# A change to a kernel

A Trainium2 kernel in raw Bass. Each change is traced through the code before it is run; then its result is given, and at the end why.

## The inputs

From the reference program:

~~~python
kernel_name = 'mk_flamingo_gated_d4_seqx_r8_4c2d30'
~~~

The reference program's inputs, by name, type and shape:

~~~text
x: float32 [16, 56, 256]
ctx_512: float32 [16, 1500, 64]
g_xattn: float32 [4]
g_ffn: float32 [4]
L0_xattn_Wq: float32 [256, 256]
L0_xattn_Wkv_expand: float32 [512, 64]
L0_xattn_Wout: float32 [256, 256]
L0_ffn_router_weight: float32 [64, 256]
L0_ffn_router_bias: float32 [64]
L0_ffn_expert_bias: float32 [64, 256]
L1_xattn_Wq: float32 [2048, 256]
L1_xattn_w_kc_q: float32 [16, 128, 192]
L1_xattn_w_kc_kv: float32 [16, 128, 64]
L1_xattn_W_qr: float32 [16, 192, 64]
L1_xattn_W_kr: float32 [16, 64, 64]
L1_xattn_Wo: float32 [256, 2048]
L1_ffn_w_gate: float32 [1024, 256]
L1_ffn_w_up: float32 [1024, 256]
L1_ffn_w_down: float32 [256, 1024]
L2_xattn_Wq: float32 [2048, 256]
L2_xattn_w_kc_q: float32 [16, 128, 192]
L2_xattn_w_kc_kv: float32 [16, 128, 64]
L2_xattn_W_qr: float32 [16, 192, 64]
L2_xattn_W_kr: float32 [16, 64, 64]
L2_xattn_Wo: float32 [256, 2048]
L2_ffn_SU_ug: float32 [256]
L2_ffn_SU_dp: float32 [1024]
L2_ffn_Wscale_ug: float32 [2048]
L2_ffn_Wscale_dp: float32 [256]
L2_ffn_W_up: float32 [1024, 256]
L2_ffn_W_gate: float32 [1024, 256]
L2_ffn_W_down: float32 [256, 1024]
L3_xattn_Wq: float32 [256, 256]
L3_xattn_Wkv_expand: float32 [512, 64]
L3_xattn_Wout: float32 [256, 256]
L3_ffn_router_w: float32 [8, 256]
L3_ffn_w_gate_up: float32 [8, 256, 1024]
L3_ffn_w_down: float32 [8, 512, 256]
L3_ffn_shared_gate_up: float32 [256, 1024]
L3_ffn_shared_down: float32 [512, 256]
~~~

## The kernel

This version passes the check below. Parts that the changes do not touch are left out, as marked.

~~~python
from contextlib import ExitStack
import numpy as np
import concourse.bass as bass
from concourse import mybir
F32 = mybir.dt.float32
F32R = mybir.dt.float32r
BF16 = mybir.dt.bfloat16
ACT = mybir.ActivationFunctionType
ALU = mybir.AluOpType
X = mybir.AxisListType.X
B, S, C = 16, 56, 256
T = B * S
TP = 2 * S
NT = T // TP
HALF = T // 2
CC = C // 128
LK, DC = 1500, 64
NH = 16
HP = NH // 2
HD = C // NH
SK = 64
# ... lines 22 to 64 left out
        self.eng, self.sem, self.n = eng, sem, 0
# ... lines 66 to 76 left out
        self.taken = []
    def place(self, name, shape, dt):
        words = -(-int(np.prod(shape[1:])) * mybir.dt.size(dt) // (4 * self.ROW)) * self.ROW
        at = 0
        for first, n in self.taken:
# ... lines 82 to 87 left out
        self.taken = sorted(self.taken + [(at, words)])
# ... lines 89 to 93 left out
        self.taken = sorted(self.taken + [(at + shift, words) for at, words in taken])
    def free(self, where):
        self.taken.remove(where)
class Alloc:
    def __init__(self, nc, ctx, stage, arena):
        self.nc, self.ctx, self.stage, self.arena = nc, ctx, stage, arena
    def sb(self, name, shape, dt=F32):
        if self.arena is None:
            return self.ctx.enter_context(self.nc.sbuf_tensor(f"{self.stage}_{name}", shape, dt))
        buffer, where = self.arena.place(f"{self.stage}_{name}", shape, dt)
        self.ctx.callback(self.arena.free, where)
        return buffer
    def ps(self, name, shape, dt=F32):
        return self.ctx.enter_context(self.nc.psum_tensor(f"{self.stage}_{name}", shape, dt))
    def sem(self, name):
        s = self.nc.alloc_semaphore(f"{self.stage}_{name}")
        USED.append(s)
        return s
# ... lines 112 to 116 left out
        self.cleared = self.a.sem("cleared")
# ... lines 118 to 124 left out
        for part in self.zeros:
            pool.memset(part, 0.0).then_inc(self.cleared, 1)
    def pad(self, engine):
        for part in self.pads:
# ... lines 129 to 152 left out
def keep_busy(pe, g, to, count):
    for _ in range(count):
        pe.matmul(to, g.ident[:, :], g.ident[:, :], start=True, stop=True)
class Norm:
    GROUPS = ((0, 5), (5, 6), (6, 7), (7, 8))
    def __init__(self, nc, a, g, turned=None, moments=False, split=None, name="ln"):
# ... lines 159 to 164 left out
        self.turned = turned or a.ps(f"{name}_turned", [128, 2, 512])
# ... lines 166 to 168 left out
        self.turned_ready = a.sem(f"{name}_turned_ready")
# ... lines 170 to 248 left out
        g, at = self.g, slice(t, t + 1)
# ... lines 250 to 293 left out
def causal_weights(nc, g, d, layer, magnitudes=False):
# ... lines 295 to 303 left out
def causal_attention(nc, g, d, layer, weights, ahead, later=None, loads=None):
    gate = g.gates[0:TP, layer:layer + 1]
    NP = B // 2
    with ExitStack() as ctx:
# ... lines 308 to 318 left out
        mx = a.sb("mx", [128, 2, NH])
# ... lines 320 to 323 left out
        norm = None if layer else Norm(nc, a, g, turned=ps_b)
# ... lines 325 to 331 left out
        ps_y = a.ps("ps_y", [128, 512])
        zeroed = a.sem("zeroed")
        prod = a.sem("prod")
        taken = a.sem("taken")
# ... lines 336 to 340 left out
        turned = a.sem("turned")
# ... lines 342 to 350 left out
        with nc.Block() as block:
# ... lines 352 to 360 left out
            def _(pool):
# ... lines 362 to 368 left out
                pool.wait_ge(taken, KV)
# ... lines 370 to 378 left out
            def _(pe):
# ... lines 380 to 385 left out
                for c in range(CC):
                    for h in range(2):
                        if n >= 2:
                            pe.wait_ge(taken, n - 1)
# ... lines 390 to 394 left out
                for m in range(CC):
                    for h in range(2):
                        pe.wait_ge(taken, n - 1)
# ... lines 398 to 402 left out
                pe.wait_ge(taken, n)
# ... lines 404 to 422 left out
                def turn_weights(p):
                    pe.wait_ge(weights_ready, p + 1)
                    for j in range(HP):
# ... lines 426 to 429 left out
                        if j % 4 == 3:
                            last.then_inc(turned, 1)
# ... lines 432 to 472 left out
            def _(act):
                def take_keys():
                    for n in range(KV):
                        c, h = n // 2, n % 2
                        act.wait_ge(prod, n + 1)
                        act.copy(kT[:, c, 8 * h:8 * h + 8, :],
                                 ps_a[:, n % 2, :].rearrange("p (b k) -> p b k", k=SK)).then_inc(taken, 1)
# ... lines 480 to 484 left out
                for n in range(KV, KV + QQ):
                    m, h = (n - KV) // 2, n % 2
                    act.wait_ge(prod, n + 1)
                    act.mul(qT[:, m, h * HALF:(h + 1) * HALF], ps_a[:, n % 2, 0:HALF], HD ** -0.5).then_inc(taken, 1)
# ... lines 489 to 499 left out
                def take_weights(p):
                    for h in range(2):
                        act.wait_ge(turned, 2 * p + h + 1)
# ... lines 503 to 506 left out
                def take_output(p):
                    act.wait_ge(o_done, p + 1)
                    act.copy(oT[:, :, p * TP:(p + 1) * TP].rearrange("q c (e s) -> q c e s", e=2),
                             ps_o[:, 0:256].rearrange("q (c e s) -> q c e s", c=2, e=2)[:, :, :, 0:S]).then_inc(o_taken, 1)
# ... lines 511 to 533 left out
            def _(dve):
# ... lines 535 to 537 left out
                def soft(p):
                    u = p % 2
                    dve.wait_ge(scores_done, p + 1)
                    if p >= 3:
                        dve.wait_ge(turned, 2 * p - 4)
# ... lines 543 to 546 left out
                    dve.tensor_tensor(sc[:, p % 3, :, :], scores, mx[:, u, :].unsqueeze(2).to_broadcast([128, NH, SK]),
                                      ALU.subtract).then_inc(shifted, 1)
# ... lines 549 to 582 left out
def top8_ffn(nc, g, weights, later):
    E = 64
    gate = g.gates[0:TP, 4:5]
    with ExitStack() as ctx:
# ... lines 587 to 591 left out
        mx = a.sb("mx", [TP, NT])
# ... lines 593 to 598 left out
        ps_y = a.ps("ps_y", [128, 2, 512])
        ps_z = a.ps("ps_z", [128, 2, 512])
        part = PlainFold(a, later, range(HP // 2), ps_z, ps_y, ps_t)
# ... lines 602 to 605 left out
        turned = a.sem("turned")
# ... lines 607 to 613 left out
        with nc.Block() as block:
# ... lines 615 to 619 left out
            def _(pe):
# ... lines 621 to 627 left out
                pe.wait_ge(part.a_ready, HP // 2)
                keep_busy(pe, g, ps_z[:, 0, 0:128], 8)
                pe.wait_ge(w_ready, 1)
                for t in range(NT):
                    pe.transpose(ps_t[0:E, t // 4, t % 4 * TP:(t % 4 + 1) * TP], e[:, t, :], g.ident[0:TP, 0:TP]).then_inc(turned, 1)
                weights.padded_all(pe)
                pe.wait_ge(wT_padded, 1)
                for t in range(NT):
# ... lines 636 to 640 left out
                    pe.matmul(ps_y[0:TP, t % 2, 0:C], turn[:, t, :], g.xn[:, t, :], start=False, stop=True).then_inc(y_done, 1)
            @block.scalar
            def _(act):
# ... lines 644 to 651 left out
                for half in range(2):
                    act.wait_ge(turned, 4 * half + 4)
                    act.copy(wT[0:E, half, :], ps_t[0:E, half, 0:4 * TP]).then_inc(wT_ready, 1)
            @block.vector
            def _(dve):
# ... lines 657 to 662 left out
                dve.tensor_tensor(e[:, :, :], e[:, :, :], wide(mx[:, :]), ALU.subtract).then_inc(shifted, 1)
# ... lines 664 to 670 left out
                dve.tensor_tensor(top[:, :], top[:, :], mx[:, :], ALU.mult).then_inc(top_ready, 1)
                step(dve.tensor_tensor(e[:, :, :], e[:, :, :], rest[:, :, :], ALU.subtract))
                dve.tensor_tensor(e[:, :, :], e[:, :, :], wide(mx[:, :]), ALU.mult).then_inc(w_ready, 1)
# ... lines 674 to 677 left out
def wait_from(eng, sem, value):
    if not (isinstance(value, int) and value <= 0):
        eng.wait_ge(sem, value)
def latent_outputs(a, norm):
    return dict(ps=norm.turned, folded=a.sem("folded"), taken=a.sem("folded_taken"))
def out_weights_tensor(pe, f, wkv, wo):
    for j in range(HP):
        if j >= 2:
            pe.wait_ge(f["taken"], j - 1)
# ... lines 687 to 690 left out
def out_weights_scalar(act, f, fold):
    for j in range(HP):
        act.wait_ge(f["folded"], j + 1)
        act.copy(fold[:, j, :], f["ps"][:, j % 2, 0:C]).then_inc(f["taken"], 1)
class LatentFirst:
    THIRD = LK // 3
    MAX_ROWS = 32
    def __init__(self, nc, g, d, layer):
        self.d = d
        self.ctx = ExitStack()
# ... lines 701 to 706 stand in the diff
    def place(self):
        a = self.a
        self.ropeT = a.sb("ropeT", [128, 2, LK])
        self.rawT = [a.sb("rawT0", [128, 2, LK])]
        self.kA = [a.sb(f"kA{u}", [128, LK], F32R) for u in range(2)]
        self.kB = [a.sb(f"kB{u}", [128, LK], F32R) for u in range(2)]
        self.high = a.sb("high", [128, LK], F32R)
        self.rope = a.sb("rope", [KP, 2, KT, DC])
# ... lines 715 to 720 stand in the diff
        return self.rawT[p % 2][:, 1, :].bitcast(F32R)
    def load_rows(self, sp, b):
        wait_from(sp, self.val_ready, b - 1)
        sp.dma_start(self.raw[b % 2][:, :, :].rearrange("p t e -> p (t e)"),
                     self.d["ctx"].rearrange("b (p n) -> b p n", p=KP)[b]).then_inc(self.raw_came[b % 2], 16)
    def load_columns(self, sp, b):
        p = b // 2
        if p >= 2:
            sp.wait_ge(self.kA_came[(2 * p - 3) % 3], 48 * ((2 * p - 3) // 3 + 1))
        for to, v, at, n in ((0, 0, 0, DC), (0, 1, DC // 2, DC // 2), (DC // 2, 1, 0, DC // 2)):
            sp.dma_start(self.rawT[p % 2][b % 2 * DC + to:b % 2 * DC + to + n, v, :],
                         self.d["ctx_cols"].rearrange("b (p n) -> b p n", p=DC)[b, at:at + n, :]).then_inc(self.rawT_came[p % 2], 16)
    def store_keys(self, sp, b):
        u, at = b % 3, b % 2 * DC
        sp.wait_ge(self.high_ready, b // 2 + 1)
        sp.dma_start(self.kA[u][0:64, :].bitcast(F32), self.high[at:at + DC, :].bitcast(F32)).then_inc(self.kA_came[u], 16)
        sp.dma_start(self.kB[u][0:64, :].bitcast(F32), self.high[at:at + DC, :].bitcast(F32)).then_inc(self.kA_came[u], 16)
        sp.wait_ge(self.low_ready, b // 2 + 1)
        sp.dma_start(self.kA[u][64:128, :].bitcast(F32), self.low(b // 2)[at:at + DC, :].bitcast(F32)).then_inc(self.kA_came[u], 16)
# ... lines 740 to 748 left out
    def fill(self, pool):
# ... lines 750 to 754 left out
        for u in range(2):
            pool.memset(self.kB[u][64:64 + self.MAX_ROWS, :].bitcast(F32), 1.0).then_inc(self.marked, 1)
        pool.wait_ge(self.marked, 2)
    def rope_product(self, pool, p, m):
        at, x = self.part(m), self.rawT[p % 2]
# ... lines 760 to 764 left out
        at, x = self.part(m), self.rawT[p % 2]
# ... lines 766 to 772 left out
    def low_keys(self, pool, p):
        pool.wait_ge(self.high_ready, p + 1)
        pool.tensor_tensor(self.low(p), self.rawT[p % 2][:, 0, :], self.high[:, :].bitcast(F32), ALU.subtract).then_inc(self.low_ready, 1)
# ... lines 776 to 793 left out
    def high_keys(self, act, p):
        act.wait_ge(self.keys_roped, 3 * p + 3)
        if p:
            act.wait_ge(self.kA_came[(2 * p - 1) % 3], 48 * ((2 * p - 1) // 3 + 1))
            act.wait_ge(self.low_ready, p)
# ... lines 799 to 810 stand in the diff
    return w
class PlainFold:
    IC = DQ // 2
    def __init__(self, a, w, js, ps_z, ps_y, ps_a):
        self.w, self.js, self.ps_z, self.ps_y, self.ps_a = w, js, ps_z, ps_y, ps_a
# ... lines 816 to 865 left out
    def take_z(self, act, i):
# ... lines 867 to 869 left out
        act.copy(self.z[:, i % 2, :, :, :].rearrange("p u e n -> p (u e n)"), self.ps_z[0:self.IC, i % 2, 0:256]).then_inc(self.z_ready, 1)
    def take_y(self, act, i):
# ... lines 872 to 874 left out
        act.copy(self.y[:, i % 2, :, :, :].rearrange("p u e n -> p (u e n)"), self.ps_y[:, i % 2, 0:256]).then_inc(self.y_ready, 1)
# ... lines 876 to 881 left out
def queries_plain(nc, g, d, q, fold, w, first):
    with ExitStack() as ctx:
        a = Alloc(nc, ctx, "q1", g.arena)
        wkv, wo, aw = w.wkv, w.wo, w.a_out
        norm = Norm(nc, a, g, moments=True)
        f = latent_outputs(a, norm)
        first.place()
        ps_z = a.ps("ps_z", [128, 2, 512])
        ps_y = a.ps("ps_y", [128, 2, 512])
# ... lines 891 to 907 stand in the diff
                    rest.tensor_step(pe, n)
                norm.tensor(pe)
# ... lines 910 to 925 stand in the diff
                    rest.scalar_step(act, n)
                    if n == 2:
                        norm.root(act)
# ... lines 929 to 942 stand in the diff
    wkr = d["L2_wkrT"].rearrange("r (j e n) -> r j e n", j=HP, e=2)
    w.wqrT = w.put([128, 2, HP, 2, DQ // 2], *((lambda b, e=e, v=v: b[64 * e:64 * e + 64, v, :, e, :], wqr[:, v, :, e, :])
                                               for e in range(2) for v in range(2)))
    w.wkrT = w.put([128, HP, 2, DC], *((lambda b, e=e: b[64 * e:64 * e + 64, :, e, :], wkr[:, :, e, :]) for e in range(2)))
    w.zeros = [w.wqrT, w.wkrT]
    w.wcq = w.put([128, NH, DQ], (None, d["L2_wcq"].rearrange("k (h i) -> k h i", h=NH)))
    w.wq = w.put([128, NH, C], (None, d["L2_wq"].rearrange("k (h n) -> k h n", h=NH)))
    return w
def queries_roped(nc, g, d, q, fold, w, first):
    LO = DQ // 2
    QUADS = NH // 4
    NU = QUADS * 2 * 3
    BUF = 3
    with ExitStack() as ctx:
# ... lines 957 to 965 left out
        Gl = [nc.alloc_sbuf_tensor_at(f"q2_G_low{k}", [128, CC, 2, 4 * LO], F32R, offset=g.q_at + 4 * T * 2 * (k + 1)) for k in range(QUADS - 1)]
        Gl.append(a.sb("G_low", [128, CC, 2, 4 * LO], F32R))
        ps_g = a.ps("ps_g", [128, 2, 2, 512])
        ps_q = a.ps("ps_q", [128, 2, 2, 512])
        norm = Norm(nc, a, g, turned=ps_q[:, 1, :, :], moments=True, split=(xh, xl))
        with ExitStack() as folding:
            b = Alloc(nc, folding, "q2_out", g.arena)
            wkv = b.sb("wkv", [128, NH, DC])
# ... lines 974 to 979 stand in the diff
        flat = lambda v, e: wqrT[:, v, :, :, :].rearrange("p j e i -> p (j e i)")[:, e]
        with nc.Block() as block:
            @block.sync
            def _(sp):
                sp.dma_start(wkv[:, :, :], d["L2_wkv"].rearrange("k (h n) -> k h n", h=NH)).then_inc(came_o, 16)
                sp.dma_start(wo[:, :, :], d["L2_wo"].rearrange("k (h n) -> k h n", h=NH)).then_inc(came_o, 16)
                sp.dma_start(rope[:, :, :, :], d["rope_q"]).then_inc(came_o, 16)
                sp.wait_ge(z_done, 3 * QUADS)
                sp.wait_ge(g_done, NH)
# ... lines 989 to 994 stand in the diff
                    k, t = n // 3, n % 3
                    if n >= 2:
                        pe.wait_ge(z_ready, n - 1)
                    for v in range(2):
                        to = ps_q[:, 0, n % 2, v * 128:(v + 1) * 128]
# ... lines 1000 to 1015 left out
                pe.wait_ge(f["taken"], HP)
                norm.tensor(pe)
                pe.wait_ge(norm.low_ready, NT)
                pe.wait_ge(z_ready, 3 * QUADS)
                pe.wait_ge(g_low, NH)
# ... lines 1021 to 1032 left out
                def narrow(n):
                    k, group, t = n // 6, n // 3, n % 3
                    if t == 0 and group >= 2:
                        pe.wait_ge(q_taken, 2 * group - 2)
# ... lines 1037 to 1042 left out
                    last.then_inc(q_done, 1)
# ... lines 1044 to 1051 left out
            def _(act):
                for n in range(3 * QUADS):
                    act.wait_ge(z_done, n + 1)
                    act.copy(z[:, n, :, :, :].rearrange("p v e n -> p (v e n)"), ps_q[:, 0, n % 2, 0:256]).then_inc(z_ready, 1)
                norm.root(act)
                for h in range(NH):
                    act.wait_ge(g_done, h + 1)
                    act.copy(G[:, :, :, h * LO:(h + 1) * LO],
# ... lines 1060 to 1062 left out
                for group in range(2 * QUADS):
                    k, h = group // 2, group % 2
                    if group == 5:
                        first.high_keys(act, 0)
# ... lines 1067 to 1072 stand in the diff
                for h in range(NH):
                    if h == 6:
                        norm.scale_all(dve)
                    dve.wait_ge(g_ready, h + 1)
                    dve.tensor_tensor(Gl[h // 4][:, :, :, h % 4 * LO:(h % 4 + 1) * LO],
                                      ps_g[:, h // 2 % 2, h % 2, 0:CC * DQ].rearrange("p (c v n) -> p c v n", c=CC, v=2),
                                      G[:, :, :, h * LO:(h + 1) * LO].bitcast(F32), ALU.subtract).then_inc(g_low, 1)
                norm.low_tiles(dve)
                dve.wait_ge(came_o, 48)
                for n in range(NU):
                    dve.wait_ge(u_done, 2 * n + 2)
                    if n >= BUF:
                        dve.wait_ge(q_done, n - BUF + 1)
# ... lines 1086 to 1091 left out
            def _(pool):
                for n in range(NU):
# ... lines 1094 to 1096 left out
                    if n == 1:
                        pool.wait_ge(f["folded"], HP)
                        first.fill(pool)
                    if 4 <= n < 7:
                        first.rope_product(pool, 0, n - 4)
                    if 7 <= n < 10:
                        first.rope_sum(pool, 0, n - 7)
                    if n == 10:
                        first.turn_rows(pool, 0)
                    if n == 11:
                        first.scale_rows(pool, 0)
                    if n == 12:
# ... lines 1109 to 1114 stand in the diff
    G8 = NH * S
    GH = G8 // 2
    QTL = G8 // 128
    NX = 3 * QTL
    THIRD, MAX_ROWS = n.THIRD, n.MAX_ROWS
    NPAIR = B // 2
    LAST = QTL - 1
    def queries_of(c, r):
        return (c % 2 * GH + (c // 2 * 128 + r)) if c < LAST else r // 64 * GH + LAST * 64
    with ExitStack() as ctx:
        a = Alloc(nc, ctx, f"latent{layer}", g.arena)
        ctx.callback(n.ctx.close)
        n.rawT.append(a.sb("rawT1", [128, 2, LK]))
        n.kA.append(a.sb("kA2", [128, LK], F32R))
        n.kB.append(a.sb("kB2", [128, LK], F32R))
# ... lines 1130 to 1143 stand in the diff
            PIECES = 2 * B
            PIECE = FF * C // (16 * PIECES)
            lanes = [nc.alloc_sbuf_tensor_at(f"latent{layer}_lanes{u}", [48, 1 + PIECE], F32, offset=g.xn_at + 4 * (QTL * 128 + u * (PIECE + 8)))
                     for u in range(2)]
            lanes_came = [a.sem(f"lanes_came{u}") for u in range(2)]
            lanes_summed = a.sem("lanes_summed")
        psW = a.ps("psW", [128, 3, 512])
        psS = a.ps("psS", [128, 2, 2, 512])
# ... lines 1152 to 1162 stand in the diff
        with nc.Block() as block:
            @block.sync
            def _(sp):
                def store_queries(b):
                    u = b % 3
                    sp.wait_ge(qh_ready, b + 1)
                    for e in range(2):
                        for r in range(2):
                            sp.dma_start(qA[u][r * 64:r * 64 + 64, e * GH:(e + 1) * GH].bitcast(F32),
                                         qh[b % 2][e * 64:e * 64 + 64, :].bitcast(F32)).then_inc(qA_came[u], 16)
                def store_low_queries(b):
                    sp.wait_ge(ql_ready, b + 1)
                    wait_from(sp, scores_done, (b - 1) * KT)
                    for e in range(2):
                        sp.dma_start(qB[b % 2][0:64, e * GH:(e + 1) * GH].bitcast(F32),
                                     ql[b % 2][e * 64:e * 64 + 64, :].bitcast(F32)).then_inc(qB_came[b % 2], 16)
# ... lines 1179 to 1188 stand in the diff
                for b in range(B - 1):
                    if magnitudes is not None:
                        load_magnitudes(2 * b)
                        load_magnitudes(2 * b + 1)
                    store_low_queries(b + 1)
# ... lines 1194 to 1205 left out
            def _(pool):
                def low_queries(b):
                    pool.wait_ge(qh_ready, b + 1)
                    if b >= 2:
# ... lines 1210 to 1225 stand in the diff
                    n.turn_rows(pool, b + 1)
                    n.scale_rows(pool, b + 1)
                    wait_from(pool, av_done, b * KT // 2)
# ... lines 1229 to 1231 left out
                    if b + 2 < B:
                        low_queries(b + 2)
# ... lines 1234 to 1237 left out
            def _(pe):
                def score_for_max(b, x, alone=False):
                    u, j, m = b % 3, x // 3, x % 3
                    if x == 0:
                        pe.wait_ge(n.kA_came[u], keys_here(b))
                        pe.wait_ge(qA_came[u], 64 * set_turn(b))
                    wait_from(pe, max_ready, b * NX + x - (5 if alone else 2))
                    pe.matmul((spare if alone and j % 2 else psW)[:, m, 0:THIRD], qA[u][:, j * 128:(j + 1) * 128], kA[u][:, n.part(m)],
                              start=True, stop=True).then_inc(max_scores, 1)
                def turn_maxima(b):
                    pe.wait_ge(maxima_ready, b + 1)
                    pe.transpose(psW[0:MAX_ROWS, 0, 0:128], mx[:, b % 2, :], g.ident[:, :]).then_inc(max_turned, 1)
                def scores(b, t):
                    u = b % 3
                    if t == 0:
                        pe.wait_ge(row_ready, b + 1)
                        pe.wait_ge(n.kA_came[u], keys_here(b))
                        pe.wait_ge(qB_came[b % 2], 32 * (b // 2) + 32)
# ... lines 1256 to 1273 left out
                def turn_output(b):
                    pe.wait_ge(o_ready, b + 1)
                    for c in range(0, LAST, 2):
                        pe.transpose(psW[:, 0, c * 64:c * 64 + 128], osb[:, c:c + 2, :].rearrange("p c n -> p (c n)"), g.ident[:, :])
                    for e in range(2):
# ... lines 1279 to 1288 stand in the diff
                    x = 0
                    for half in range(2):
                        for i in range(ROUND):
                            scores(b, half * ROUND + i)
                            for _ in range(AFTER[half][i] if ahead else 0):
                                if x == sum(AFTER[0]):
                                    wait_from(pe, out_taken, b)
                                score_for_max(b + 1, x)
                                x += 1
                        for i in range(ROUND):
                            attend(b, half * ROUND + i)
                            if i == 0 and half == 0 and b:
                                if ahead:
                                    pe.wait_ge(max_ready, (b + 1) * NX + x)
# ... lines 1303 to 1307 left out
            def _(act):
                def high_queries(b):
                    if b >= 2:
                        act.wait_ge(qA_came[(b - 2) % 3], 64 * set_turn(b - 2))
                        act.wait_ge(ql_ready, b - 1)
                    act.copy(qh[b % 2][:, :].rearrange("p (j s) -> p j s", s=S), q[:, :, b * S:(b + 1) * S]).then_inc(qh_ready, 1)
                def take_output(b):
                    act.wait_ge(out_turned, b + 1)
                    act.copy(q[:, :, b * S:(b + 1) * S], psW[:, 0, 0:GH].rearrange("p (j s) -> p j s", s=S)).then_inc(out_taken, 1)
                def exp(b, t):
# ... lines 1318 to 1324 stand in the diff
                        exp(b, t)
                        if t == ROUND - 1:
                            if b:
                                take_output(b - 1)
                            if b + 2 < B:
                                high_queries(b + 2)
# ... lines 1331 to 1334 left out
            def _(dve):
                def maximum(b, x, alone=False):
                    j, m = x // 3, x % 3
                    bank = (spare if alone and j % 2 else psW)[:, m, :]
                    dve.wait_ge(max_scores, b * NX + x + 1)
                    dve.tensor_reduce(bank[:, THIRD + j:THIRD + j + 1], bank[:, 0:THIRD], mybir.AxisListType.X, ALU.max).then_inc(max_ready, 1)
                def maxima(b, alone=False):
                    dve.wait_ge(max_ready, b * NX + NX)
                    if alone:
                        dve.tensor_reduce(mx[:, b % 2, 1:QTL:2], spare[:, 0:3, THIRD + 1:THIRD + QTL:2].rearrange("p m j -> p j m"),
                                          mybir.AxisListType.X, ALU.max)
                    step = 2 if alone else 1
                    dve.tensor_reduce(mx[:, b % 2, 0:QTL:step], psW[:, 0:3, THIRD:THIRD + QTL:step].rearrange("p m j -> p j m"),
# ... lines 1348 to 1354 stand in the diff
                                      psW[0:MAX_ROWS, 0, 0:128].unsqueeze(1).to_broadcast([MAX_ROWS, QTL, 128]), mask[:, :, :], ALU.mult).then_inc(row_ready, 1)
                def normalise(b):
                    dve.wait_ge(av_done, (b + 1) * KT // 2)
# ... lines 1358 to 1360 left out
                    dve.tensor_tensor(osb[:, :, :], sums[:, :, 0:DC], rec[:, :].unsqueeze(2).to_broadcast([128, QTL, DC]), ALU.mult).then_inc(o_ready, 1)
                def sum_magnitudes(m):
                    dve.wait_ge(lanes_came[m % 2], 16 * (m // 2 + 1))
                    dve.wait_ge(lanes_summed, m + 1)
                    dve.tensor_reduce(lanes[(m + 1) % 2][:, 0:1] if m + 1 < PIECES else magnitudes, lanes[m % 2][:, :], X, ALU.add,
# ... lines 1366 to 1375 stand in the diff
                    if b:
                        normalise(b - 1)
                    if ahead:
                        for x in range(NX):
                            maximum(b + 1, x)
                        maxima(b + 1)
# ... lines 1382 to 1393 left out
        norm = Norm(nc, a, g)
# ... lines 1395 to 1439 left out
def latent_layer(nc, g, d, layer, queries, weights, following, magnitudes=None):
    first = LatentFirst(nc, g, d, layer)
# ... lines 1442 to 1452 left out
        last = eng.tensor_tensor(pick(dst, 1), pick(src, 0), pick(src, 1), ALU.subtract)
# ... lines 1454 to 1457 left out
class TernaryWeights(Weights):
# ... lines 1459 to 1462 left out
        self.part = self.put([48, 3], (None, d["lanes"]))
# ... lines 1464 to 1481 left out
    def early_tensor(self, pe, t, ps):
        if t == 3:
            pe.wait_ge(self.filled, 3)
            pe.wait_ge(self.sums_ready, 1)
            pe.matmul(ps[:, 0:3], self.onesm[0:48, :], self.part[:, :], start=True, stop=True).then_inc(self.summed, 1)
    def early_vector(self, dve, t, ps):
        step = self.step = self.step or Chain(dve, self.chain)
        if t == 2:
            self.wait(dve)
            dve.tensor_scalar(self.part[:, :], self.part[:, :], self.g.magnitudes[:, :], None, ALU.mult).then_inc(self.sums_ready, 1)
# ... lines 1492 to 1506 left out
def ternary_ffn(nc, g, w, ahead):
    NF = FF // 128
    NPX = NT // 2
    with ExitStack() as ctx:
# ... lines 1511 to 1528 left out
        ps_y = a.ps("ps_y", [128, 2, 512])
# ... lines 1530 to 1534 left out
        with nc.Block() as block:
# ... lines 1536 to 1638 left out
            def _(act):
# ... lines 1640 to 1654 left out
                def take_h(t):
# ... lines 1656 to 1658 left out
                    act.copy(hT[:, :, :].rearrange("p (u k) n -> p u (k n)", u=2), ps_t[:, :, 0:4 * TP]).then_inc(hT_ready, 1)
# ... lines 1660 to 1664 left out
                def take_quantised(t):
# ... lines 1666 to 1668 left out
                    act.copy(yqT[:, :, :].rearrange("p k n -> p (k n)"), ps_t[:, 0, :].bitcast(BF16)[:, 0:NF * TP]).then_inc(yqT_ready, 1)
# ... lines 1670 to 1752 left out
class HadamardWeights(Weights):
# ... lines 1754 to 1776 left out
    def early_scalar(self, act, t):
        if 3 <= t < 7:
            v, w, cols = self.cols(t - 3)
            self.wait(act)
            act.copy(self.high[v][:, :, cols], w[:, :, cols]).then_inc(self.w_high, 1)
    def early_vector(self, dve, t, ps):
# ... lines 1783 to 1791 left out
        if 3 <= t < 7:
            v, w, cols = self.cols(t - 3)
            dve.wait_ge(self.w_high, t - 2)
            dve.tensor_tensor(self.low[v][:, :, cols], w[:, :, cols], self.high[v][:, :, cols].bitcast(F32), ALU.subtract).then_inc(self.w_low, 1)
# ... lines 1796 to 1806 left out
        norm = Norm(nc, a, g)
# ... lines 1808 to 1909 left out
    w.before = w.put([TP, TP], (None, d["before"]))
# ... lines 1911 to 1920 left out
def experts_ffn(nc, g, d, weights, out):
    F4 = F3 // 128
    gate = g.gates[0:TP, 7:8]
    with ExitStack() as ctx:
        a = Alloc(nc, ctx, "ffn3", g.arena)
        rw, later, before, numbers, wsgu, wsdn = weights.rw, weights.later, weights.before, weights.numbers, weights.wsgu, weights.wsdn
# ... lines 1927 to 1930 left out
        first = a.sb("first", [TP, NT])
# ... lines 1932 to 2181 left out
def program(nc, d, out):
    USED.clear()
    with ExitStack() as ctx:
# ... lines 2185 to 2187 left out
        g.xn_at = -(-nc.sbuf_base // 32) * 32
        g.xn = a.sb("xn", [TP, NT, C])
        g.xnT_at = -(-nc.sbuf_base // 32) * 32
        g.xnT = a.sb("xnT", [128, CC, T])
# ... lines 2192 to 2197 left out
        with ExitStack() as latent:
# ... lines 2199 to 2221 left out
            first, kept = g.arena.base, list(ahead.a.arena.taken)
            g.arena.ctx.close()
        w, w.a.arena = ahead, g.arena
        g.arena = Arena(nc, "arena3", LAST_WORDS)
# ... lines 2226 to 2235 left out
def layouts(i):
    f = lambda v: np.ascontiguousarray(v)
    r = {"x": f(i["x"].reshape(T, C)), "g_xattn": f(i["g_xattn"].reshape(1, 4)), "g_ffn": f(i["g_ffn"].reshape(1, 4))}
    first = i["ctx_512"][:, :SK].transpose(2, 0, 1)
# ... lines 2240 to 2284 left out
~~~

## The check

Each version is built for the chip and then run in the instruction-level simulator with its race detector on. The run must end, and the outputs must be finite and agree with the reference within bounds. A version can fail by a data race, a semaphore race, a deadlock, NaN or inf, wrong values, a read of memory that it has not written, or a refusal by the build. The simulator fills memory that was never written with NaN and refuses most reads of bytes that still belong to an earlier tile.

## Change 1, to the kernel above

~~~diff
--- before.py
+++ after.py
@@ -701,6 +701,11 @@
         self.a = a = Alloc(nc, self.ctx, f"latent{layer}", g.arena)
         self.raw_came = [a.sem(f"raw_came{u}") for u in range(2)]
         self.rawT_came = [a.sem(f"rawT_came{u}") for u in range(2)]
+        self.qA_came = [a.sem(f"qA_came{u}") for u in range(3)]
+        self.qB_came = [a.sem(f"qB_came{u}") for u in range(2)]
+        self.qh_ready, self.ql_ready, self.max_scores, self.max_ready, self.maxima_ready, self.empty = (
+            a.sem(n) for n in ("qh_ready", "ql_ready", "max_scores", "max_ready", "maxima_ready", "empty"))
+        self.nc, self.g, self.layer, self.maxima_made = nc, g, layer, False
         self.kA_came = [a.sem(f"kA_came{u}") for u in range(3)]
         self.tables, self.tablesT, self.filled, self.marked, self.roped, self.val_ready, self.product, self.keys_roped, self.high_ready, self.low_ready = (
             a.sem(n) for n in ("tables", "tablesT", "filled", "marked", "roped", "val_ready", "product", "keys_roped", "high_ready", "low_ready"))
@@ -715,6 +720,41 @@
         self.raw = [a.sb("raw0", [KP, KT, DC])]
         self.turned_half = a.sb("turned_half", [KP, KT, DC])
         self.val = [a.sb("val0", [KP, KT, DC + 1])]
+    def place_queries(self, beside):
+        GH = HP * S
+        fixed = lambda name, shape, dt, at: self.nc.alloc_sbuf_tensor_at(f"latent{self.layer}_{name}", shape, dt, offset=self.g.xn_at + at)
+        self.qB = fixed("qB0", [128, 2 * GH], F32R, 0)
+        self.qA = self.a.sb("qA0", [128, 2 * GH], F32R)
+        if beside:
+            at = 8 * GH
+            self.qh, self.ql = (fixed(name, [128, GH], F32R, at + 4 * GH * n) for n, name in enumerate(("qh0", "ql0")))
+            self.mx = fixed("mx", [128, 2, self.MAX_ROWS], F32, at + 8 * GH)
+        else:
+            self.qh, self.ql = (self.a.sb(name, [128, GH], F32R) for name in ("qh0", "ql0"))
+            self.mx = self.a.sb("mx", [128, 2, self.MAX_ROWS])
+    def empty_queries(self, pool, norm):
+        pool.wait_ge(norm.turned_ready, NT)
+        pool.memset(self.mx[:, :, :], 0.0).then_inc(self.empty, 1)
+        pool.wait_ge(self.empty, 1)
+        pool.memset(self.qB[64:128, :].bitcast(F32), 0.0).then_inc(self.empty, 1)
+        pool.wait_ge(self.empty, 2)
+    def high_queries(self, act, q):
+        act.copy(self.qh[:, :].rearrange("p (j s) -> p j s", s=S), q[:, :, 0:S]).then_inc(self.qh_ready, 1)
+    def low_queries(self, pool, q):
+        pool.wait_ge(self.qh_ready, 1)
+        pool.tensor_tensor(self.ql[:, :].rearrange("p (j s) -> p j s", s=S), q[:, :, 0:S],
+                           self.qh[:, :].bitcast(F32).rearrange("p (j s) -> p j s", s=S), ALU.subtract).then_inc(self.ql_ready, 1)
+    def store_queries(self, sp):
+        GH = HP * S
+        sp.wait_ge(self.qh_ready, 1)
+        for e in range(2):
+            for r in range(2):
+                sp.dma_start(self.qA[r * 64:r * 64 + 64, e * GH:(e + 1) * GH].bitcast(F32),
+                             self.qh[e * 64:e * 64 + 64, :].bitcast(F32)).then_inc(self.qA_came[0], 16)
+        sp.wait_ge(self.ql_ready, 1)
+        for e in range(2):
+            sp.dma_start(self.qB[0:64, e * GH:(e + 1) * GH].bitcast(F32),
+                         self.ql[e * 64:e * 64 + 64, :].bitcast(F32)).then_inc(self.qB_came[0], 16)
     def part(self, m):
         return slice(m * self.THIRD, (m + 1) * self.THIRD)
     def low(self, p):
@@ -799,12 +839,15 @@
         act.copy(self.high[:, :], self.rawT[p % 2][:, 0, :]).then_inc(self.high_ready, 1)
 def plain_weights(nc, g, d):
     w = Weights(nc, g, "q1_w")
+    w.folding = ExitStack()
+    kept, w.a = w.a, Alloc(nc, w.folding, "q1_fold", g.arena)
     both = lambda name, n: [d[name].rearrange("r (j e i) -> r j e i", j=HP, e=2)[:, :, e, :] for e in range(2)]
     w.wqrT = w.put([128, HP, DQ], *((lambda v, e=e: v[64 * e:64 * e + 64, :, :], both("L1_wqrT", DQ)[e]) for e in range(2)))
     w.wkrT = w.put([128, HP, 2, DC], *((lambda v, e=e: v[64 * e:64 * e + 64, :, e, :], both("L1_wkrT", DC)[e]) for e in range(2)))
     w.zeros = [w.wkrT]
     w.wcqT = w.put([DQ // 2, 2, NH, HK], (None, d["L1_wcqT"].rearrange("i (u h k) -> i u h k", u=2, h=NH)))
     w.wq = w.put([128, NH, C], (None, d["L1_wq"].rearrange("k (h n) -> k h n", h=NH)))
+    w.a = kept
     w.wkv = w.put([128, NH, DC], (None, d["L1_wkv"].rearrange("k (h n) -> k h n", h=NH)))
     w.wo = w.put([128, NH, C], (None, d["L1_wo"].rearrange("k (h n) -> k h n", h=NH)))
     w.a_out = w.a.sb("a", [128, HP, CC, 2, DC])
@@ -891,17 +934,26 @@
         ps_q = a.ps("ps_q", [128, 2, 512])
         rest = PlainFold(a, w, range(HP // 2, HP), ps_z, ps_y, ps_q)
         q_done, q_taken = a.sem("q_done"), a.sem("q_taken")
+        w.folding.close()
+        first.place_queries(beside=False)
+        first.maxima_made = True
+        MAX, QTL = NH * S * 3 // 128, NH * S // 128
+        parts = a.sb("parts", [128, 3, QTL])
+        max_bank = lambda x: (norm.turned, ps_z, ps_y)[x % 6 // 2][:, x % 2, 0:first.THIRD]
         with nc.Block() as block:
             @block.sync
             def _(sp):
                 first.load(sp)
                 first.store(sp)
+                first.store_queries(sp)
             @block.gpsimd
             def _(pool):
                 first.fill(pool)
                 first.rope_keys(pool, 0)
                 first.rope_rows(pool, 0)
                 first.low_keys(pool, 0)
+                first.empty_queries(pool, norm)
+                first.low_queries(pool, q)
             @block.tensor
             def _(pe):
                 for n in range(rest.steps):
@@ -910,16 +962,29 @@
                 pe.wait_ge(norm.xnT_ready, NT)
                 out_weights_tensor(pe, f, wkv, wo)
                 pe.wait_ge(rest.a_ready, HP // 2)
-                n = 0
-                for j in range(HP):
-                    for h in range(2):
-                        if n >= 2:
-                            pe.wait_ge(q_taken, n - 1)
-                        for c in range(CC):
-                            last = pe.matmul(ps_q[:, n % 2, 0:HALF], aw[:, j, c, :, :], g.xnT[:, c, h * HALF:(h + 1) * HALF],
-                                             start=(c == 0), stop=(c == CC - 1))
-                        last.then_inc(q_done, 1)
-                        n += 1
+                def queries(n):
+                    h, j = n // HP, n % HP
+                    if n >= 2:
+                        pe.wait_ge(q_taken, n - 1)
+                    for c in range(CC):
+                        last = pe.matmul(ps_q[:, n % 2, 0:HALF], aw[:, j, c, :, :], g.xnT[:, c, h * HALF:(h + 1) * HALF],
+                                         start=(c == 0), stop=(c == CC - 1))
+                    last.then_inc(q_done, 1)
+                def score_for_max(x):
+                    j, m = x // 3, x % 3
+                    wait_from(pe, first.max_ready, x - 5)
+                    pe.matmul(max_bank(x), first.qA[:, j * 128:(j + 1) * 128], first.kA[0][:, first.part(m)],
+                              start=True, stop=True).then_inc(first.max_scores, 1)
+                x = 0
+                for n in range(2 * HP):
+                    queries(n)
+                    if n == 2 * HP - 6:
+                        pe.wait_ge(f["taken"], HP)
+                        pe.wait_ge(first.kA_came[0], 48)
+                        pe.wait_ge(first.qA_came[0], 64)
+                    for _ in range(max(0, n - 2 * HP + 7) and (3 if n < 2 * HP - 3 else 4)):
+                        score_for_max(x)
+                        x += 1
             @block.scalar
             def _(act):
                 for n in range(rest.steps):
@@ -929,14 +994,23 @@
                 norm.scalar_tiles(act)
                 out_weights_scalar(act, f, fold)
                 for n in range(2 * HP):
-                    j, h = n // 2, n % 2
+                    h, j = n // HP, n % HP
                     act.wait_ge(q_done, n + 1)
                     act.copy(q[:, j, h * HALF:(h + 1) * HALF], ps_q[:, n % 2, 0:HALF]).then_inc(q_taken, 1)
+                    if n == HP - 1:
+                        act.wait_ge(q_taken, HP)
+                        first.high_queries(act, q)
                     if n == 3:
                         first.high_keys(act, 0)
             @block.vector
             def _(dve):
                 norm.vector(dve)
+                for x in range(MAX):
+                    dve.wait_ge(first.max_scores, x + 1)
+                    dve.tensor_reduce(parts[:, x % 3, x // 3:x // 3 + 1], max_bank(x), X, ALU.max).then_inc(first.max_ready, 1)
+                dve.wait_ge(first.max_ready, MAX)
+                dve.wait_ge(first.empty, 2)
+                dve.tensor_reduce(first.mx[:, 0, 0:QTL], parts[:, :, :].rearrange("p m j -> p j m"), X, ALU.max).then_inc(first.maxima_ready, 1)
 def roped_weights(nc, g, d):
     w = Weights(nc, g, "q2_w")
     wqr = d["L2_wqrT"].rearrange("r (v j e i) -> r v j e i", v=2, j=HP, e=2)
@@ -974,6 +1048,7 @@
             wo = b.sb("wo", [128, NH, C])
         w.ctx.close()
         first.place()
+        first.place_queries(beside=True)
         f = latent_outputs(a, norm)
         z_done, z_ready, g_done, g_ready, g_low, u_done, u_scaled, u_ready, q_done, q_taken = (
             a.sem(n) for n in ("z_done", "z_ready", "g_done", "g_ready", "g_low", "u_done", "u_scaled", "u_ready", "q_done", "q_taken"))
@@ -989,6 +1064,7 @@
                 sp.wait_ge(f["folded"], HP)
                 first.load(sp)
                 first.store(sp)
+                first.store_queries(sp)
             @block.tensor
             def _(pe):
                 for n in range(3 * QUADS):
@@ -1067,6 +1143,9 @@
                     for bank in range(2):
                         act.wait_ge(q_done, 3 * group + 2 + bank)
                         act.copy(q[:, 2 * k + bank, h * HALF:(h + 1) * HALF], ps_q[:, group % 2, bank, 0:HALF]).then_inc(q_taken, 1)
+                    if group == 2 * QUADS - 2:
+                        act.wait_ge(q_taken, 2 * group + 2)
+                        first.high_queries(act, q)
             @block.vector
             def _(dve):
                 norm.all_moments(dve)
@@ -1109,6 +1188,9 @@
                         first.add_rows(pool, 0)
                     if n == 17:
                         first.low_keys(pool, 0)
+                    if n == 18:
+                        first.empty_queries(pool, norm)
+                first.low_queries(pool, q)
 def latent_attention(nc, g, d, layer, q, n, magnitudes=None):
     ROUND = KT // 2
     AFTER = ((2, 2, 2, 2, 1, 1), (2, 2, 2, 2, 2, 1))
@@ -1130,14 +1212,14 @@
         n.raw.append(a.sb("raw1", [KP, KT, DC]))
         n.val.append(a.sb("val1", [KP, KT, DC + 1]))
         kA, kB, val = n.kA, n.kB, n.val
-        qh = [a.sb(f"qh{u}", [128, GH], F32R) for u in range(2)]
-        qA = [a.sb(f"qA{u}", [128, G8], F32R) for u in range(3)]
-        ql = [a.sb(f"ql{u}", [128, GH], F32R) for u in range(2)]
-        qB = [a.sb(f"qB{u}", [128, G8], F32R) for u in range(2)]
+        qh = [n.qh, a.sb("qh1", [128, GH], F32R)]
+        qA = [n.qA] + [a.sb(f"qA{u}", [128, G8], F32R) for u in range(1, 3)]
+        ql = [n.ql, a.sb("ql1", [128, GH], F32R)]
+        qB = [n.qB, a.sb("qB1", [128, G8], F32R)]
         w = [nc.alloc_sbuf_tensor_at(f"latent{layer}_w{u}", [KP, G8], F32, offset=g.xnT_at + 4 * G8 * u) for u in range(2)]
         w += [a.sb(f"w{u}", [KP, G8]) for u in range(2, ROUND)]
-        mask = nc.alloc_sbuf_tensor_at(f"latent{layer}_mask", [MAX_ROWS, QTL, 128], F32, offset=g.xn_at)
-        mx = a.sb("mx", [128, 2, MAX_ROWS])
+        mask = a.sb("mask", [MAX_ROWS, QTL, 128])
+        mx = n.mx
         rec = a.sb("rec", [128, QTL])
         osb = a.sb("osb", [128, QTL, DC])
         if magnitudes is not None:
@@ -1152,11 +1234,11 @@
         psO = a.ps("psO", [128, 512])
         sums = psO[:, 0:QTL * (DC + 1)].rearrange("p (c n) -> p c n", n=DC + 1)
         spare = psS[:, :, :, :].rearrange("p u h n -> p (u h) n")
-        qA_came = [a.sem(f"qA_came{u}") for u in range(3)]
-        qB_came = [a.sem(f"qB_came{u}") for u in range(2)]
-        names = ("mask_came", "cleared", "qh_ready", "ql_ready", "max_scores", "max_ready", "maxima_ready", "max_turned", "row_ready",
+        qA_came, qB_came, qh_ready, ql_ready = n.qA_came, n.qB_came, n.qh_ready, n.ql_ready
+        max_scores, max_ready, maxima_ready = n.max_scores, n.max_ready, n.maxima_ready
+        names = ("mask_came", "cleared", "max_turned", "row_ready",
                  "scores_done", "exp_done", "av_done", "rec_ready", "o_ready", "out_turned", "out_taken")
-        (mask_came, cleared, qh_ready, ql_ready, max_scores, max_ready, maxima_ready, max_turned, row_ready,
+        (mask_came, cleared, max_turned, row_ready,
          scores_done, exp_done, av_done, rec_ready, o_ready, out_turned, out_taken) = (a.sem(n) for n in names)
         set_turn = lambda b: b // 3 + 1
         keys_here = lambda b: 48 * set_turn(b)
@@ -1179,10 +1261,8 @@
                 def load_magnitudes(m):
                     sp.wait_ge(lanes_summed, max(m, 1))
                     sp.dma_start(lanes[m % 2][:, 1:1 + PIECE], d["L1_lanes"][:, m * PIECE:(m + 1) * PIECE]).then_inc(lanes_came[m % 2], 16)
-                store_queries(0)
                 store_queries(1)
                 sp.dma_start(mask[:, :, :], d["max_mask"].rearrange("p (c n) -> p c n", n=128)).then_inc(mask_came, 16)
-                store_low_queries(0)
                 n.load_columns(sp, 2)
                 n.load_columns(sp, 3)
                 n.load_rows(sp, 1)
@@ -1210,16 +1290,14 @@
                         pool.wait_ge(qB_came[b % 2], 32 * (b // 2))
                     pool.tensor_tensor(ql[b % 2][:, :].rearrange("p (j s) -> p j s", s=S), q[:, :, b * S:(b + 1) * S],
                                        qh[b % 2][:, :].bitcast(F32).rearrange("p (j s) -> p j s", s=S), ALU.subtract).then_inc(ql_ready, 1)
-                pool.memset(mx[:, :, :], 0.0).then_inc(cleared, 1)
+                pool.memset(qB[1][64:128, :].bitcast(F32), 0.0).then_inc(cleared, 1)
+                pool.wait_ge(cleared, 1)
                 pool.memset(val[1][:, :, DC:DC + 1], 1.0).then_inc(cleared, 1)
                 pool.wait_ge(cleared, 2)
-                for u in range(2):
-                    pool.memset(qB[u][64:128, :].bitcast(F32), 0.0).then_inc(cleared, 1)
                 pool.memset(kB[2][64:128, :].bitcast(F32), 0.0).then_inc(cleared, 1)
-                pool.wait_ge(cleared, 5)
+                pool.wait_ge(cleared, 3)
                 pool.memset(kB[2][64:64 + MAX_ROWS, :].bitcast(F32), 1.0).then_inc(cleared, 1)
-                pool.wait_ge(cleared, 6)
-                low_queries(0)
+                pool.wait_ge(cleared, 4)
                 low_queries(1)
                 n.rope_keys(pool, 1)
                 for b in range(B - 1):
@@ -1279,10 +1357,10 @@
                         last = pe.matmul(psW[e * 64:e * 64 + 64, 0, LAST * 64:GH], osb[:, LAST, :], g.ident[:, e * 64:e * 64 + 64],
                                          start=True, stop=True, tile_position=(0, e * 64))
                     last.then_inc(out_turned, 1)
-                keep_busy(pe, g, psO[:, 0:128], 18)
-                pe.wait_ge(cleared, 6)
-                for x in range(NX):
-                    score_for_max(0, x, alone=True)
+                keep_busy(pe, g, psO[:, 0:128], 6)
+                if not n.maxima_made:
+                    for x in range(NX):
+                        score_for_max(0, x, alone=True)
                 turn_maxima(0)
                 for b in range(B):
                     ahead = b + 1 < B
@@ -1318,7 +1396,6 @@
                     act.wait_ge(scores_done, b * KT + t + 1)
                     wait_from(act, av_done, (b * KT + t - ROUND) // 2 + 1)
                     act.activation(w[t % ROUND][:, :].rearrange("p (h n) -> p h n", h=2), psS[0:KP, t % 2, :, 0:GH], ACT.Exp).then_inc(exp_done, 1)
-                high_queries(0)
                 high_queries(1)
                 for b in range(B):
                     for t in range(KT):
@@ -1348,7 +1425,8 @@
                                       mybir.AxisListType.X, ALU.max).then_inc(maxima_ready, 1)
                 def take_maxima(b):
                     dve.wait_ge(max_turned, b + 1)
-                    dve.wait_ge(cleared, 6)
+                    if b:
+                        dve.wait_ge(cleared, 4)
                     dve.wait_ge(mask_came, 16)
                     wait_from(dve, scores_done, (b - 1) * KT)
                     dve.tensor_tensor(qB[b % 2][64:64 + MAX_ROWS, :].rearrange("p (c n) -> p c n", n=128),
@@ -1366,10 +1444,11 @@
                                       apply_absolute_value=True).then_inc(lanes_summed, 1)
                 if magnitudes is not None:
                     dve.memset(lanes[0][:, 0:1], 0.0).then_inc(lanes_summed, 1)
-                dve.wait_ge(cleared, 6)
-                for x in range(NX):
-                    maximum(0, x, alone=True)
-                maxima(0, alone=True)
+                dve.wait_ge(n.empty, 2)
+                if not n.maxima_made:
+                    for x in range(NX):
+                        maximum(0, x, alone=True)
+                    maxima(0, alone=True)
                 take_maxima(0)
                 for b in range(B):
                     ahead = b + 1 < B
~~~

### Trace

1. Hunks in order.
 - LatentFirst gains the `qA_came`, `qB_came`, `qh_ready`, `ql_ready`, `max_*` and `empty` semaphores.
 - New helpers: `place_queries` (qB0 at xn_at, and qA0, qh0, ql0, mx), `empty_queries`, `high_queries`, `low_queries`, `store_queries`.
 - `plain_weights` puts four weights under `w.folding`.
 - `queries_plain` closes `folding`, reorders the queries to h-major, and adds 21 max scores over the banks of `norm.turned`, ps_z and ps_y, with `parts`.
 - `queries_roped` places, stores, copies and empties for batch 0.
 - `latent_attention` reuses these buffers and semaphores, moves mask out of xn, renumbers `cleared` from 6 to 4, drops the PE wait on it, and makes the batch-0 maxima conditional.

2. Bytes at xn_at. GH = 8*56 = 448. qB0 takes 896*4 = 3584 bytes. With `beside`, qh0 is at 3584..5376, ql0 at 5376..7168 and mx at 7168..7424. xn holds 8*256*4 = 8192 bytes, so all fit. Do the `lanes` tiles collide? They start at 4*896 = 3584, exactly after qB0. They load `L1_lanes`, and layer 1 uses `beside=False`, so qh0, ql0 and mx are not there. No overlap.

3. Is xn still being read when it is overwritten? Pool waits `norm.turned_ready, NT` before both memsets. The transposes are the last readers that the printed structure suggests, but the Norm body is left out, including how often `turned_ready` rises. In q2, qh0 is written by ScalarE at group 6, after `q_done` values from matmuls issued after `norm.tensor`. The Trainium skill on TensorE states that matmuls complete in program order, so those transposes are finished. ql0 follows `qh_ready`.

4. Does anything still read the memory that `w.folding.close()` frees? The close runs while the kernel is built, yet `rest.tensor_step` reads those weights in the block. New tenants may land there. PE runs all rest steps, then `norm.tensor`, then `rest.a_ready`, then the queries. qh0 is written after `q_taken >= 8`, qA0 and ql0 after `qh_ready`, and `parts` after `max_scores`. mx is the early one: its memset waits for `turned_ready >= NT`, whose transposes stand behind every rest matmul in PE order. That wait covers it.

5. Frees: `ctx.callback(self.arena.free, where)` removes the exact tuple, and the kept allocation in `w.a` stays separate. wkv, wo and a_out remain placed. The freed wq alone is 16384 bytes; the additions are about 3584+3584+256+84. The space growth in q1 is negative. q2 adds 3584 in the arena for qA0. In latent, mask replaces qB0 byte for byte. The arena capacity and its fragmentation cannot be formed from the printed lines.

6. q2's qA0 may overlay wkv, wo or the closed w. SP waits `z_done`, `g_done` and `folded` before `first.load`, and `store_queries` comes later on SP, behind `qh_ready`. Closed.

7. h-major queries: n=0..7 is h=0, j=0..7; n=8..15 is h=1. ScalarE uses the same mapping. At n=7 it waits `q_taken >= 8`, so all eight j with columns 0:448 are present and the copy of 0:56 is complete. In q2, group 6 has made 2*7 = 14 increments and the wait is 2*6+2 = 14. h=0 of k=0..3 is written by groups 0, 2, 4 and 6. Both copies read finished data.

8. Score count: `max(0, n-9) and (...)` gives 0 up to n=9; n=10, 11, 12 give 3 each; n=13, 14, 15 give 4 each: 21. MAX = 2688//128 = 21. The last x=20 has j=6, columns 768..896 of qA0, within 896. THIRD = 500 fits a 512 bank.

9. Bank reuse: x and x-6 share a bank. x=6 waits `max_ready >= 1`, x=20 waits 15, so reduce x-6 is done each time. First use: turned needs the fold copies, covered by `f["taken"] >= HP` at n=10 before x=0; ps_z and ps_y belong to `rest`, covered by `a_ready`, since its last products consume the z and y copies. ps_q is not among the score banks, so ScalarE copying it and VectorE reducing use different banks. `start=True` covers old bits.

10. Could the new PE waits form a cycle? At n=10 PE needs `kA_came[0] >= 48` and `qA_came[0] >= 64`. The latter is four DMAs of 16, behind `qh_ready` at ScalarE n=7. That copy needs only `q_done` 8. `high_keys` at n=3 needs Pool roping and SP loads. Pool's `low_keys` precedes `empty_queries`, whose PE transposes were issued earlier. `first.store` is partly left out; its printed key part needs only high and low keys. 48 equals the three key DMAs of b=0. No cycle appears.

11. VectorE: `parts[:, x%3, x//3]` fills 3x7. The final reduce waits `max_ready >= 21` and `empty >= 2`, so its own writes and Pool's memset of mx are visible. mx columns 7..31 remain zero for the later 32-row transpose.

12. q2 Pool: n reaches 23, so n==18 fires once, after `low_keys` at 17. `low_queries` is after the loop. ScalarE high keys at group 5 precede the group 6 copy. Nothing it waits for depends on that last Pool instruction.

13. Latent semaphores: `max_scores`, `max_ready` = 21 and `maxima_ready` = 1 enter for layer 1, equal to what the skipped loop would give. b=1, x=0 waits 21+0-2 = 19 and passes at once. Does it overwrite psW bank 0 while mx's transpose there is being read? `scores(0,0)` waits `row_ready >= 1` first, set by the VectorE instruction that reads it. x=3 waits 22. Middle batches keep the old arithmetic. Layer 2 enters with zero and runs the alone loop, PE waiting for kA and `qA_came >= 64`.

14. The removed PE wait `cleared, 6` guarded mx, qB[0], qB[1], kB[2] and val[1]. Count now: qB[1] 1, val[1] 2, kB[2] zeros 3, ones 4. `take_maxima(1)` waits 4 and then gives `row_ready` 2; PE's `scores(1,0)` waits for that. `attend(1)` reads val[1] later and `scores(2)` reads kB[2] later. Batch 0 uses qB0, whose rows 64:128 are behind VectorE's `n.empty >= 2` and `row_ready` 1. The chain holds.

15. Batch 1 and reuse: `high_queries(1)` raises `qh_ready` to 2, `low_queries(1)` waits for 2, and `store_low_queries(1)` waits `ql_ready` 2. `high_queries(2)` rewrites qh0 after `qA_came[0] >= 64` and `ql_ready >= 1`. `low_queries(2)` rewrites ql0 after `qB_came[0] >= 32`, two DMAs of 16. PE's `scores(0,0)` also waits 32. The in-flight DMAs that cross the block end are thus awaited.

16. Names: latent keeps qA1, qA2, qh1, ql1 and qB1 beside the 0 versions, and the duplicate semaphore names were removed. Operands are as before: Pool touches SBUF only, and PSUM is reduced by VectorE.

17. Forecast: no fault follows. The riskiest access is Pool's memset of mx over released fold weights and of qB0 over xn; `pool.wait_ge(norm.turned_ready, NT)` closes it. The remaining doubt is arena space and the Norm lines left out. A pass is expected.

Verdict before the run: it passes the check (chance of passing: 83 in 100).

### Result

The version passed the check. It also gave the right result on a Trainium2 chip.

## Why change 1 passed

A near version failed with a data race:

~~~text
RaceCondition: Single-core race (core 0)
READ(latent_q) without proper synchronization with prior op WRITE(latent_q) which is Activation instruction #146, but this READ is only synchronized with Activation instructions through #145.
Prior Instruction I-1699 : ACT TensorCopy wait:S[q1_q_done]>=7 out=[dt.float32@latent_q_set+5376:[[7168, 128], [1, 448]]] in=[dt.float32@q1_ps_q_set:[[1024, 128], [1, 448]]]  update:S[q1_q_taken]++1
Current Instruction I-1702 : ACT TensorCopy out=[dt.float32r@latent1_qh0_59_1348_set:[[448, 128], [1, 448]]] in=[dt.float32@latent_q_set:[[7168, 128], [896, 8], [1, 56]]]  update:S[latent1_qh_ready]++1
~~~

From that version to this one:

~~~diff
--- before.py
+++ after.py
@@ -999,4 +999,5 @@
                     act.copy(q[:, j, h * HALF:(h + 1) * HALF], ps_q[:, n % 2, 0:HALF]).then_inc(q_taken, 1)
                     if n == HP - 1:
+                        act.wait_ge(q_taken, HP)
                         first.high_queries(act, q)
                     if n == 3:
@@ -1144,4 +1145,5 @@
                         act.copy(q[:, 2 * k + bank, h * HALF:(h + 1) * HALF], ps_q[:, group % 2, bank, 0:HALF]).then_inc(q_taken, 1)
                     if group == 2 * QUADS - 2:
+                        act.wait_ge(q_taken, 2 * group + 2)
                         first.high_queries(act, q)
             @block.vector
~~~

The weakest place is the batch-0 copy, moved from `latent_attention` into the query blocks. ScalarE now reads `q[:, :, 0:S]` right after its own writes to `q`. `act.wait_ge(q_taken, HP)` keeps it right: copies n=0..7 give 8 increments and, in the new h-major order, cover all eight j at h=0.

The near version lacks that wait. Its message names the write I-1699, `q1_q_done>=7`, which is n=6; its offset 5376 is 6*896, so j=6. The read is I-1702, into qh0. Order was proven only through #145, the copy n=5. That fits the code: copy n=7 waits for `q_done` 8, and the PE product n=7 had waited for `q_taken` 6, which is copies 0..5. Copies 6 and 7 were ordered by nothing but ScalarE's queue.

The deciding rule comes from the message: an engine's queue order alone does not order its read after its write. The Trainium skill's VectorE page agrees, reporting stale same-engine reads on trn2, one ScalarE case among them.

The second added wait does the same for the roped queries: groups 0..6 give 14, and it asks 2*6+2 = 14. Its absence alone was not run. The version without the waits has no chip run shown.

The trace in hindsight. The forecast was right. Step 7 decided it: `q_taken >= 8` and 14 are met only when every h=0 slice of `q` is complete. The recounts hold: 21 scores, `max_ready` 1 and 15 for x=6 and x=20, `cleared` ending at 4, xn bytes up to 7424 of 8192. Step 17 named the memsets of mx and qB0 as the riskiest access, while the near run broke at step 7's read. Steps 3, 4, 9 and 10 rest partly on left-out bodies of Norm, PlainFold and `first.store`, and step 5 left the arena total open. The pass settles that the build finds space and that the simulator sees no race there; the chip run gave right results.

To carry over. When a copy moves out of a later block to sit behind the same engine's writes of its source, check for a wait on those writes' own semaphore, and count that it covers the last slice read in the loop order now used.
